# Edge passes: one-hot builds and accumulator adds interleaved on the Vector engine, with new pipeline lags in all three kinds of pass

A Trainium2 kernel in raw Bass, reviewed for correctness before it was run.

## The reference

~~~python
import numpy as np
import jax
import jax.numpy as jnp
def _softmax(x, axis=-1):
    return jax.nn.softmax(x, axis=axis)
def _gelu(x):
    return jax.nn.gelu(x, approximate=True)
def _silu(x):
    return jax.nn.silu(x)
def _sigmoid(x):
    return jax.nn.sigmoid(x)
def _layernorm(x, axis=-1, eps=1e-05):
    m = jnp.mean(x, axis=axis, keepdims=True)
    v = jnp.var(x, axis=axis, keepdims=True)
    return (x - m) / jnp.sqrt(v + eps)
def _scatter_add(tgt, idx, src, axis=0):
    return tgt.at[idx].add(src)
def _segment_sum(src, seg, n):
    return jax.ops.segment_sum(src, seg, n)
kernel_name = 'mk_gnn_preln_d4_gnn_r8_b04897'
def setup_inputs(seed: int=0):
    np.random.seed(seed)
    _w = jnp.asarray
    def _rec_inputs():
        import jax
        import jax.numpy as jnp
        _gk = jax.random.key(seed)
        x = -0.0001006 + 1 * jax.random.normal(jax.random.fold_in(_gk, 1), (6250, 96), jnp.float32)
        src = jax.random.randint(jax.random.fold_in(_gk, 2), (200000,), 0, 6250, jnp.int32)
        dst = jnp.minimum((6250 * jax.random.uniform(jax.random.fold_in(_gk, 3), (200000,)) ** 2.0).astype(jnp.int32), 49999)
        _o = jnp.argsort(dst, stable=True)
        src = src[_o]
        dst = dst[_o]
        edge_attr_17 = jax.random.uniform(jax.random.fold_in(_gk, 11), (200000, 17), jnp.float32, 0.0, 1)
        edge_attr_32 = 0.000196303 + 1.00016 * jax.random.normal(jax.random.fold_in(_gk, 12), (200000, 32), jnp.float32)
        return (x, src, dst, edge_attr_17, edge_attr_32)
    x, src, dst, edge_attr_17, edge_attr_32 = _rec_inputs()
    def _L0_gnn_setup():
        import jax, jax.numpy as jnp
        import numpy as np
        N_NODES = 6250
        N_EDGES = 100000
        D_IN = 96
        D_OUT = 96
        key = jax.random.key(seed)
        k1, k2, k3, k4 = jax.random.split(key, 4)
        x = jax.random.normal(k1, (N_NODES, D_IN), dtype=jnp.float32)
        edge_index = jax.random.randint(k2, (2, N_EDGES), 0, N_NODES, dtype=jnp.int64)
        W = jax.random.normal(k3, (D_IN, D_OUT), dtype=jnp.float32) * (1.0 / np.sqrt(D_IN))
        b = jax.random.normal(k4, (D_OUT,), dtype=jnp.float32) * 0.01
        return {'x': x, 'edge_index': edge_index, 'W': W, 'b': b}
    _L0_gnn_all = _L0_gnn_setup()
    _L0_gnn_in = {k: v for k, v in _L0_gnn_all.items() if k in ('W', 'b')}
    del _L0_gnn_all
    def _L1_gnn_setup():
        import jax, jax.numpy as jnp
        import numpy as np
        N, E = (6250, 100000)
        ND, ED = (96, 32)
        def _gelu(x):
            return jax.nn.gelu(x, approximate=False)
        key = jax.random.key(seed)
        ks = jax.random.split(key, 16)
        s = lambda fan_in: 1.0 / np.sqrt(fan_in)
        inp = {'x': jax.random.normal(ks[0], (N, ND), jnp.float32), 'edge_index': jax.random.randint(ks[1], (2, E), 0, N, jnp.int32), 'edge_attr': jax.random.normal(ks[2], (E, ED), jnp.float32), 'mW1': jax.random.uniform(ks[3], (ND + ED, ND), jnp.float32, -s(ND + ED), s(ND + ED)), 'mb1': jnp.zeros((ND,), jnp.float32), 'mW2': jax.random.uniform(ks[4], (ND, ND), jnp.float32, -s(ND), s(ND)), 'mb2': jnp.zeros((ND,), jnp.float32), 'gW1': jax.random.uniform(ks[5], (ND + ED, ND), jnp.float32, -s(ND + ED), s(ND + ED)), 'gb1': jnp.zeros((ND,), jnp.float32), 'gW2': jax.random.uniform(ks[6], (ND, 1), jnp.float32, -s(ND), s(ND)), 'gb2': jnp.zeros((1,), jnp.float32), 'uW1': jax.random.uniform(ks[7], (2 * ND, ND), jnp.float32, -s(2 * ND), s(2 * ND)), 'ub1': jnp.zeros((ND,), jnp.float32), 'uW2': jax.random.uniform(ks[8], (ND, ND), jnp.float32, -s(ND), s(ND)), 'ub2': jnp.zeros((ND,), jnp.float32), 'ln_g': jnp.ones((ND,), jnp.float32), 'ln_b': jnp.zeros((ND,), jnp.float32)}
        return inp
    _L1_gnn_all = _L1_gnn_setup()
    _L1_gnn_in = {k: v for k, v in _L1_gnn_all.items() if k in ('mW1', 'mb1', 'mW2', 'mb2', 'gW1', 'gb1', 'gW2', 'gb2', 'uW1', 'ub1', 'uW2', 'ub2', 'ln_g', 'ln_b')}
    del _L1_gnn_all
    def _L2_gnn_setup():
        import jax, jax.numpy as jnp
        import numpy as np
        N = 6250
        E = 100000
        D = 96
        ED = 17
        key = jax.random.key(seed)
        ks = jax.random.split(key, 12)
        x = jax.random.normal(ks[0], (N, D), dtype=jnp.float32)
        edge_index = jax.random.randint(ks[1], (2, E), 0, N, dtype=jnp.int64)
        edge_attr = jax.random.uniform(ks[2], (E, ED), dtype=jnp.float32)
        s = 1.0 / np.sqrt(ED)
        W1 = jax.random.uniform(ks[3], (D, ED), jnp.float32, -s, s)
        b1 = jax.random.uniform(ks[4], (D,), jnp.float32, -s, s)
        s = 1.0 / np.sqrt(D)
        W2 = jax.random.uniform(ks[5], (D, D), jnp.float32, -s, s)
        b2 = jax.random.uniform(ks[6], (D,), jnp.float32, -s, s)
        Ws = jax.random.uniform(ks[7], (D, D), jnp.float32, -s, s)
        bs = jax.random.uniform(ks[8], (D,), jnp.float32, -s, s)
        Wn = jax.random.uniform(ks[9], (D, D), jnp.float32, -s, s)
        bn = jax.random.uniform(ks[10], (D,), jnp.float32, -s, s)
        return {'x': x, 'edge_index': edge_index, 'edge_attr': edge_attr, 'W1': W1, 'b1': b1, 'W2': W2, 'b2': b2, 'Ws': Ws, 'bs': bs, 'Wn': Wn, 'bn': bn}
    _L2_gnn_all = _L2_gnn_setup()
    _L2_gnn_in = {k: v for k, v in _L2_gnn_all.items() if k in ('W1', 'b1', 'W2', 'b2', 'Ws', 'bs', 'Wn', 'bn')}
    del _L2_gnn_all
    def _L3_gnn_setup():
        import jax, jax.numpy as jnp
        import numpy as np
        N_NODES = 6250
        N_EDGES = 100000
        D = 96
        N_LAYERS = 3
        key = jax.random.key(seed)
        ks = jax.random.split(key, 8)
        s = 1.0 / np.sqrt(D)
        x = jax.random.normal(ks[0], (N_NODES, D), dtype=jnp.float32)
        edge_index = jax.random.randint(ks[1], (2, N_EDGES), 0, N_NODES, dtype=jnp.int32)
        W_in = jax.random.normal(ks[2], (D, D), dtype=jnp.float32) * s
        b_in = jnp.zeros((D,), dtype=jnp.float32)
        gcn_W = jax.random.normal(ks[3], (N_LAYERS, D, D), dtype=jnp.float32) * s
        gcn_b = jnp.zeros((N_LAYERS, D), dtype=jnp.float32)
        W_out = jax.random.normal(ks[4], (D, D), dtype=jnp.float32) * s
        b_out = jnp.zeros((D,), dtype=jnp.float32)
        return {'x': x, 'edge_index': edge_index, 'W_in': W_in, 'b_in': b_in, 'gcn_W': gcn_W, 'gcn_b': gcn_b, 'W_out': W_out, 'b_out': b_out}
    _L3_gnn_all = _L3_gnn_setup()
    _L3_gnn_in = {k: v for k, v in _L3_gnn_all.items() if k in ('W_in', 'b_in', 'gcn_W', 'gcn_b', 'W_out', 'b_out')}
    del _L3_gnn_all
    return {'x': x, 'src': src, 'dst': dst, 'edge_attr_17': edge_attr_17, 'edge_attr_32': edge_attr_32, 'L0_gnn_W': _L0_gnn_in['W'], 'L0_gnn_b': _L0_gnn_in['b'], 'L1_gnn_mW1': _L1_gnn_in['mW1'], 'L1_gnn_mb1': _L1_gnn_in['mb1'], 'L1_gnn_mW2': _L1_gnn_in['mW2'], 'L1_gnn_mb2': _L1_gnn_in['mb2'], 'L1_gnn_gW1': _L1_gnn_in['gW1'], 'L1_gnn_gb1': _L1_gnn_in['gb1'], 'L1_gnn_gW2': _L1_gnn_in['gW2'], 'L1_gnn_gb2': _L1_gnn_in['gb2'], 'L1_gnn_uW1': _L1_gnn_in['uW1'], 'L1_gnn_ub1': _L1_gnn_in['ub1'], 'L1_gnn_uW2': _L1_gnn_in['uW2'], 'L1_gnn_ub2': _L1_gnn_in['ub2'], 'L1_gnn_ln_g': _L1_gnn_in['ln_g'], 'L1_gnn_ln_b': _L1_gnn_in['ln_b'], 'L2_gnn_W1': _L2_gnn_in['W1'], 'L2_gnn_b1': _L2_gnn_in['b1'], 'L2_gnn_W2': _L2_gnn_in['W2'], 'L2_gnn_b2': _L2_gnn_in['b2'], 'L2_gnn_Ws': _L2_gnn_in['Ws'], 'L2_gnn_bs': _L2_gnn_in['bs'], 'L2_gnn_Wn': _L2_gnn_in['Wn'], 'L2_gnn_bn': _L2_gnn_in['bn'], 'L3_gnn_W_in': _L3_gnn_in['W_in'], 'L3_gnn_b_in': _L3_gnn_in['b_in'], 'L3_gnn_gcn_W': _L3_gnn_in['gcn_W'], 'L3_gnn_gcn_b': _L3_gnn_in['gcn_b'], 'L3_gnn_W_out': _L3_gnn_in['W_out'], 'L3_gnn_b_out': _L3_gnn_in['b_out']}
def reference(x, src, dst, edge_attr_17, edge_attr_32, L0_gnn_W, L0_gnn_b, L1_gnn_mW1, L1_gnn_mb1, L1_gnn_mW2, L1_gnn_mb2, L1_gnn_gW1, L1_gnn_gb1, L1_gnn_gW2, L1_gnn_gb2, L1_gnn_uW1, L1_gnn_ub1, L1_gnn_uW2, L1_gnn_ub2, L1_gnn_ln_g, L1_gnn_ln_b, L2_gnn_W1, L2_gnn_b1, L2_gnn_W2, L2_gnn_b2, L2_gnn_Ws, L2_gnn_bs, L2_gnn_Wn, L2_gnn_bn, L3_gnn_W_in, L3_gnn_b_in, L3_gnn_gcn_W, L3_gnn_gcn_b, L3_gnn_W_out, L3_gnn_b_out):
    import jax
    import jax.numpy as jnp
    def _L0_gnn_ref(x, edge_index, W, b):
        import jax, jax.numpy as jnp
        import numpy as np
        N_NODES = 6250
        N_EDGES = 100000
        D_IN = 96
        D_OUT = 96
        num_nodes = x.shape[0]
        src, dst = (edge_index[0], edge_index[1])
        messages = x[src] @ W + b
        out = jax.ops.segment_sum(messages, dst, num_segments=num_nodes)
        deg = jax.ops.segment_sum(jnp.ones((dst.shape[0],), dtype=x.dtype), dst, num_segments=num_nodes)
        deg = jnp.clip(deg, 1.0, None)
        return out / deg[:, None]
    def _L1_gnn_ref(x, edge_index, edge_attr, mW1, mb1, mW2, mb2, gW1, gb1, gW2, gb2, uW1, ub1, uW2, ub2, ln_g, ln_b):
        import jax, jax.numpy as jnp
        import numpy as np
        N, E = (6250, 100000)
        ND, ED = (96, 32)
        def _gelu(x):
            return jax.nn.gelu(x, approximate=False)
        src, dst = (edge_index[0], edge_index[1])
        edge_input = jnp.concatenate([x[src], edge_attr], axis=-1)
        messages = _gelu(edge_input @ mW1 + mb1) @ mW2 + mb2
        gates = jax.nn.sigmoid(_gelu(edge_input @ gW1 + gb1) @ gW2 + gb2)
        aggregated = jax.ops.segment_sum(messages * gates, dst, num_segments=x.shape[0])
        combined = jnp.concatenate([x, aggregated], axis=-1)
        update = _gelu(combined @ uW1 + ub1) @ uW2 + ub2
        h = x + update
        mu = jnp.mean(h, axis=-1, keepdims=True)
        var = jnp.mean(jnp.square(h - mu), axis=-1, keepdims=True)
        return (h - mu) * jax.lax.rsqrt(var + 1e-05) * ln_g + ln_b
    def _L2_gnn_ref(x, edge_index, edge_attr, W1, b1, W2, b2, Ws, bs, Wn, bn):
        import jax, jax.numpy as jnp
        import numpy as np
        N = 6250
        E = 100000
        D = 96
        ED = 17
        src, dst = (edge_index[0], edge_index[1])
        h = jax.nn.relu(edge_attr @ W1.T + b1)
        w = h @ W2.T + b2
        msg = w * x[src]
        agg = jax.ops.segment_sum(msg, dst, num_segments=x.shape[0])
        return jax.nn.relu(x @ Ws.T + bs + agg @ Wn.T + bn)
    def _L3_gnn_ref(x, edge_index, W_in, b_in, gcn_W, gcn_b, W_out, b_out):
        import jax, jax.numpy as jnp
        import numpy as np
        N_NODES = 6250
        N_EDGES = 100000
        D = 96
        N_LAYERS = 3
        N = x.shape[0]
        loop = jnp.arange(N, dtype=edge_index.dtype)
        row = jnp.concatenate([edge_index[0], loop])
        col = jnp.concatenate([edge_index[1], loop])
        deg = jax.ops.segment_sum(jnp.ones_like(col, dtype=x.dtype), col, num_segments=N)
        dinv = jnp.where(deg > 0, jax.lax.rsqrt(deg), 0.0)
        norm = (dinv[row] * dinv[col])[:, None]
        def gcn_conv(h, W, b):
            hw = h @ W.T
            msg = norm * hw[row]
            out = jax.ops.segment_sum(msg, col, num_segments=N)
            return out + b
        h = jax.nn.relu(x @ W_in.T + b_in)
        for l in range(N_LAYERS):
            h = h + jax.nn.relu(gcn_conv(h, gcn_W[l], gcn_b[l]))
        return h @ W_out.T + b_out
    edge_index = jnp.stack([src, dst])
    h = jnp.maximum(_layernorm(x, axis=-1), 0.0)
    x = x + _L0_gnn_ref(h, edge_index, L0_gnn_W, L0_gnn_b)
    h = jnp.maximum(_layernorm(x, axis=-1), 0.0)
    x = x + _L1_gnn_ref(h, edge_index, edge_attr_32, L1_gnn_mW1, L1_gnn_mb1, L1_gnn_mW2, L1_gnn_mb2, L1_gnn_gW1, L1_gnn_gb1, L1_gnn_gW2, L1_gnn_gb2, L1_gnn_uW1, L1_gnn_ub1, L1_gnn_uW2, L1_gnn_ub2, L1_gnn_ln_g, L1_gnn_ln_b)
    h = jnp.maximum(_layernorm(x, axis=-1), 0.0)
    x = x + _L2_gnn_ref(h, edge_index, edge_attr_17, L2_gnn_W1, L2_gnn_b1, L2_gnn_W2, L2_gnn_b2, L2_gnn_Ws, L2_gnn_bs, L2_gnn_Wn, L2_gnn_bn)
    h = jnp.maximum(_layernorm(x, axis=-1), 0.0)
    x = x + _L3_gnn_ref(h, edge_index, L3_gnn_W_in, L3_gnn_b_in, L3_gnn_gcn_W, L3_gnn_gcn_b, L3_gnn_W_out, L3_gnn_b_out)
    return x
_drawn_inputs = setup_inputs
def setup_inputs(seed=0):
    import zlib
    import numpy as np
    out = dict(_drawn_inputs(seed))
    spreads = {'L1_gnn_mb1': (0.0, 0.268),
     'L1_gnn_mb2': (0.0, 0.1),
     'L1_gnn_gb1': (0.0, 2.0),
     'L1_gnn_ub1': (0.0, 0.312),
     'L1_gnn_ub2': (0.0, 0.1),
     'L1_gnn_ln_g': (1.0, 0.2),
     'L1_gnn_ln_b': (0.0, 0.1),
     'L3_gnn_b_in': (0.0, 0.1),
     'L3_gnn_gcn_b': (0.0, 0.1),
     'L3_gnn_b_out': (0.0, 0.1)}
    factors = {'edge_attr_32': 2.904,
     'L0_gnn_b': 6.821,
     'L1_gnn_gW1': 8.0,
     'L1_gnn_gW2': 8.0,
     'L2_gnn_bs': 3.592,
     'L2_gnn_bn': 3.707}
    for name, (base, spread) in spreads.items():
        noise = np.random.default_rng([zlib.crc32(name.encode()), seed]).standard_normal(out[name].shape)
        drawn = base * np.exp(spread * noise) if base else spread * noise
        out[name] = jnp.asarray(drawn.astype(out[name].dtype))
    for name, factor in factors.items():
        out[name] = (out[name] * factor).astype(out[name].dtype)
    return out
~~~

## The kernel before

This version passed the check below.

Parts that the change does not touch are left out, as marked.

~~~python
import numpy as np
import concourse.bass as bass
from concourse import mybir
from contextlib import ExitStack
F32 = mybir.dt.float32
I32 = mybir.dt.int32
ALU = mybir.AluOpType
ACT = mybir.ActivationFunctionType
AX = mybir.AxisListType
SP, PE, DVE, POOL, ACTE = (mybir.EngineType.SP, mybir.EngineType.PE, mybir.EngineType.DVE,
                           mybir.EngineType.Pool, mybir.EngineType.Activation)
P = 128
N, D, E = 6250, 96, 200000
EA, EB = 32, 17
NB = -(-N // P)
NP = NB * P
FULL = N // P
REST = N - FULL * P
SC = 16
COLS = -(-(-(-E // P)) // SC) * SC
LAST = E - (P - 1) * COLS
assert 0 < LAST <= COLS and LAST % SC == 0
G = 4
GPI = 6
TILES = (COLS * P + NB * (P - 1)) // P
TURNS = -(-TILES // (G * GPI))
Q = TURNS * GPI
T = Q * G
SLOTS = T * P
R_A, R_ONE_A, R_B, R_ONE_B = 0, EA, EA + 1, EA + 1 + EB
R_SRC, R_LANE = R_ONE_B + 1, R_ONE_B + 2
RW = R_LANE + 1
KA, KB = EA + 1, EB + 1
GB = 7
GS = NB // GB
EPS = 1e-5
class Signal:
    def __init__(self, ctx, nc, name):
        self.sem = ctx.enter_context(nc.semaphore(name))
        self.n = 0
def chain(eng, sig, ins):
    ins.then_inc(sig.sem, 1)
    sig.n += 1
    eng.wait_ge(sig.sem, sig.n)
def turns(eng, stages):
    def turn(i):
        for s in range(GPI):
            for work, lag in stages:
                q = i * GPI + (s - lag)
                if isinstance(i, int) and not 0 <= q < Q:
                    continue
                work(q, i if s >= lag else i - 1, (s - lag) % GPI)
    turn(0)
    with eng.Fori(1, TURNS) as i:
        turn(i)
    turn(TURNS)
def wait_past(eng, sem, base, q):
    if isinstance(q, int) and q <= 0:
        return
    eng.wait_ge(sem, base + q)
def graph_kernel(nc, x_in, src_in, dst_in, e17, e32, w):
    out_h = w["out"]
    top = ExitStack()
    with top:
        def sem(name):
            return Signal(top, nc, name)
        def sbuf(name, shape, dt=F32, ctx=top):
            return ctx.enter_context(nc.sbuf_tensor(name, shape, dt))
        rec_h = nc.dram_tensor("edge_records", (SLOTS, RW), F32, kind="Internal").ap()
        tab_h = nc.dram_tensor("node_rows", (NP, D), F32, kind="Internal").ap()
        tab2_h = nc.dram_tensor("node_rows_wide", (NP, 2 * D), F32, kind="Internal").ap()
        rec_groups = rec_h.rearrange("(q p j) w -> q p (j w)", p=P, j=G)
        tab_v = tab_h.rearrange("(b p) d -> p b d", p=P)
        tab2_v = tab2_h.rearrange("(b p) d -> p b d", p=P)
        x = sbuf("x", [P, NB, D])
        h = sbuf("h", [P, NB, D])
        accT = sbuf("accT", [D + 1, NP])
        src_all = sbuf("src_all", [P, T], I32)
        lane_all = sbuf("lane_all", [P, T])
        tile_col = sbuf("tile_col", [1, T], I32)
        rdeg = sbuf("rdeg", [P, NB])
        dinv = sbuf("dinv", [P, NB])
        iota = sbuf("iota", [P, P])
        ident = sbuf("ident", [P, P])
        s_sum = sbuf("s_sum", [P, NB])
# ... lines 86 to 89 left out
        w1n = sbuf("w1n", [D, 2 * D])
        w1e = sbuf("w1e", [KA, 2 * D])
        w2m = sbuf("w2m", [D + 1, D])
        gw2 = sbuf("gw2", [P, D])
# ... lines 94 to 116 left out
        steps_up = sem("steps_up")
        columns = sem("columns")
        filled = sem("filled")
        pattern = sem("pattern")
# ... lines 121 to 137 left out
        scatter_go = sem("scatter_go")
        rec_ready = [sem(f"rec_ready{k}") for k in range(GPI)]
        gather_go = sem("gather_go")
        passed_t = sem("passed_t")
        passed_v = sem("passed_v")
        gathered = [sem(f"gathered{k}") for k in range(GPI)]
        fields = sem("fields")
        hot = sem("hot")
        summed = sem("summed")
        added = sem("added")
        attrT = sem("attrT")
        attrT_kept = sem("attrT_kept")
        edge_mm = sem("edge_mm")
        edge_used = sem("edge_used")
        edge_act = sem("edge_act")
        edge_mm2 = sem("edge_mm2")
        logits = sem("logits")
        gate_ready = sem("gate_ready")
        gate1 = sem("gate1")
        def dyn(start, n):
            return bass.ds(start, n)
        sort_ctx = ExitStack()
        with sort_ctx:
            def tmp(name, shape, dt=F32):
                return sbuf(name, shape, dt, sort_ctx)
            dst_i = tmp("dst_i", [P, COLS], I32)
            src_i = tmp("src_i", [P, COLS], I32)
# ... lines 165 to 184 left out
            FK = 12
# ... lines 186 to 190 left out
            PC = T // 4
            assert T % 4 == 0 and PC <= 512 and T % FK == 0
            with nc.psum_tensor("ps_sort", [P, 6, 512], F32) as ps, nc.Block("sort") as block:
                @block.sync
# ... lines 195 to 209 left out
                def _(a):
# ... lines 211 to 236 left out
                    for dst, src in loads:
                        a.dma_start(dst, src).then_inc(stored.sem, 16)
                    a.wait_ge(stored.sem, 16 * len(loads))
                    stored.n = 16 * len(loads)
                @block.gpsimd
# ... lines 242 to 255 left out
                MADE = 8
                @block.vector
                def _(v):
# ... lines 259 to 276 left out
                    with v.Fori(0, NB) as b:
                        v.tensor_scalar(mask[:, :], blk_f[:, :], iota[:, dyn(b, 1)], None, ALU.is_equal,
                                        ALU.add, accum_out=count[:, dyn(b, 1)]).then_inc(vec.sem, 1)
                        v.wait_ge(vec.sem, n0 + b + 1)
                    vec.n = n0 + NB
# ... lines 282 to 297 left out
                    v.tensor_copy(diag[:, :], diag[:, :]).then_inc(steps_up.sem, 1)
                    v.wait_ge(columns.sem, 1)
                    for c in range(4):
                        chain(v, vec, v.tensor_scalar(tile_col[:, c * PC:(c + 1) * PC], ps[0:1, 2 + c, 0:PC],
                                                      -float(P), None, ALU.add))
                    n0 = vec.n
                    with v.Fori(0, NB) as b:
                        v.tensor_scalar(mask[:, :], blk_f[:, :], iota[:, dyn(b, 1)], None,
                                        ALU.is_equal).then_inc(vec.sem, 1)
                        v.wait_ge(vec.sem, n0 + b * 3 + 1)
                        v.tensor_tensor_scan(rank[:, :], ones_c[:, :], mask[:, :], offs[:, dyn(b, 1)],
                                             ALU.mult, ALU.add).then_inc(vec.sem, 1)
                        v.wait_ge(vec.sem, n0 + b * 3 + 2)
                        v.sem_inc(passed_v.sem, 1)
# ... lines 312 to 326 left out
                def _(pe):
# ... lines 328 to 333 left out
                    for c in range(4):
                        last = pe.matmul(ps[0:1, 2 + c, 0:PC], block_w[:, :], tile_no[:, c * PC:(c + 1) * PC],
                                         start=True, stop=True)
                    last.then_inc(columns.sem, 1)
            HC = SC // 2
            with nc.Block("scatter") as block:
                a_rows = e32[0:(P - 1) * COLS, :].rearrange("(p j) c -> p j c", j=COLS)
                b_rows = e17[0:(P - 1) * COLS, :].rearrange("(p j) c -> p j c", j=COLS)
                LT = LAST // SC
                ST = COLS // SC
# ... lines 344 to 350 left out
                def _(sp):
                    def load(i, k, last):
# ... lines 353 to 355 left out
                        for st, rows, flat in ((st_a, a_rows, e32), (st_b, b_rows, e17)):
                            sp.dma_start(st[0:96, k], rows[0:96, dyn(col, HC), :]).then_inc(stage_in[k].sem, 16)
                            sp.dma_start(st[96:P - 1, k],
                                         rows[96:P - 1, dyn(col, HC), :]).then_inc(stage_in[k].sem, 16)
                            if last:
                                sp.dma_start(st[P - 1:P, k].rearrange("p j c -> p (j c)"),
# ... lines 362 to 380 left out
                def _(v):
                    v.sem_inc(packed_b.sem, 2)
                    n0 = vec.n
                    def body(i, k):
# ... lines 385 to 389 left out
                        v.tensor_copy(rec[:, k, :, R_LANE], lane_f[:, cols])
                        v.tensor_copy(slot_ring[:, k, :], slot_i[:, cols]).then_inc(packed_b.sem, 1)
                    both(v, body)
                @block.gpsimd
                def _(g):
                    def body(i, k):
# ... lines 396 to 398 left out
                        for j in range(HC):
                            g.indirect_dma_start(
                                out=rec_h, out_offset=bass.IndirectOffsetOnAxis(ap=slot_ring[:, k, j:j + 1], axis=0),
                                in_=rec[:, k, j, :], in_offset=None).then_inc(scattered[k].sem, 16)
                    both(g, body)
                    for k in range(2):
# ... lines 405 to 411 left out
        with nc.Block("ones") as block:
# ... lines 413 to 417 left out
            def _(v):
                v.tensor_tensor(wsT[D:D + 1, :], wsT[D:D + 1, :], bn_row[D:D + 1, :], ALU.add).then_inc(vec.sem, 1)
                vec.n += 1
                v.tensor_scalar(half_gb2[:, :], gb2[:, :], 0.5, None, ALU.mult).then_inc(vec.sem, 1)
                vec.n += 1
                v.wait_ge(vec.sem, vec.n)
        def rows_bc(t):
            return t[:, :].unsqueeze(2).to_broadcast([P, NB, D])
        def norm_steps(block, src, dst, sq, finish, n_done=1):
            @block.vector
            def _(v):
                chain(v, vec, v.reduce_sum(s_sum[:, :], src[:, :, :], AX.X))
                chain(v, vec, v.tensor_scalar(s_sum[:, :], s_sum[:, :], 1.0 / D, None, ALU.mult))
                chain(v, centred, v.tensor_tensor(dst[:, :, :], src[:, :, :], rows_bc(s_sum), ALU.subtract))
                v.wait_ge(squared.sem, centred.n)
                chain(v, vec, v.reduce_sum(s_var[:, :], sq[:, :, :], AX.X))
                chain(v, variance, v.tensor_scalar(s_var[:, :], s_var[:, :], 1.0 / D, EPS, ALU.mult, ALU.add))
                v.wait_ge(deviated.sem, centred.n)
                chain(v, vec, v.reciprocal(s_rstd[:, :], s_std[:, :]))
# ... lines 437 to 445 left out
        def norm_relu(table):
            with nc.Block() as block, nc.sbuf_tensor(nc_name("sq"), [P, NB, D], F32) as sq:
                def finish(v):
                    chain(v, normed, v.scalar_tensor_tensor(out=h[:, :, :], in0=h[:, :, :], scalar=0.0,
                                                            in1=rows_bc(s_rstd), op0=ALU.max, op1=ALU.mult))
                norm_steps(block, x, h, sq, finish)
                @block.gpsimd
                def _(g):
                    g.memset(accT[:, :], 0.0).then_inc(made.sem, 1)
                if table:
                    @block.sync
# ... lines 457 to 462 left out
        def nc_name(s):
            names[0] += 1
            return f"{s}_{names[0]}"
        def transpose_nodes(src, dstT):
            with nc.psum_tensor(nc_name("psT"), [P, 2, 4, P], F32) as ps, nc.Block() as block:
# ... lines 468 to 479 left out
                def _(a):
                    with a.Fori(0, GS) as s:
                        a.wait_ge(turned.sem, s + (t0 + 1))
                        a.activation(dstT[0:D, dyn(s * (GB * P), GB * P)], flat[0:D, 0:GB * P],
                                     ACT.Copy).then_inc(turned_kept.sem, 1)
                turned.n += GS
                turned_kept.n += GS
        def node_product(terms, width, reader, use_scalar=False, extra=None):
            per = 1 if width > P else 4
            banks = -(-GB // (2 if width > P else 4))
            pitch = 512 // (2 if width > P else 4)
            with nc.psum_tensor(nc_name("psN"), [P, banks * 512 // pitch, pitch], F32) as ps, \
                    nc.Block() as block:
                p0, k0 = product.n, product_kept.n
                @block.tensor
                def _(pe):
                    for s in range(GS):
                        pe.wait_ge(product_kept.sem, s + k0)
                        for j in range(GB):
                            for n, (rowsT, k, wt) in enumerate(terms):
                                last = pe.matmul(ps[:, j, 0:width], rowsT[0:k, (s * GB + j) * P:(s * GB + j + 1) * P], wt,
                                                 start=(n == 0), stop=(n == len(terms) - 1))
                        last.then_inc(product.sem, 1)
                reader(block, ps, p0)
# ... lines 504 to 507 left out
        def edge_pass(kind, table, width, first=False):
            recs = kind != "copy" or first
            ctx = ExitStack()
            with ctx:
                def tmp(name, shape, dt=F32):
                    return sbuf(nc_name(name), shape, dt, ctx)
                def psum(name, shape):
                    return ctx.enter_context(nc.psum_tensor(nc_name(name), shape, F32))
                gw = width + 1 if first else width
                M = D + 1 if (first or kind == "gated") else D
                rows = tmp("rows", [P, GPI, G, gw])
                hots = tmp("hots", [P, 2, G, P])
                ps_sum = psum("ps_sum", [P, 2, G, P])
                if recs:
                    ring = tmp("rec_ring", [P, GPI, G * RW])
                    ring_v = ring[:, :, :].rearrange("p s (j w) -> p s j w", j=G)
                else:
                    idx_ring = tmp("idx_ring", [P, GPI, G], I32)
                if kind == "gated":
                    ps_t = psum("ps_t", [P, 2, 512])
                    ps_e = psum("ps_e", [P, 2, 2, 512])
                    aT = tmp("aT", [KA, 2, 512])
                    act_ring = tmp("act_ring", [P, 3, G, 2, D + 1])
                    z = tmp("z", [P, 3, G])
                    th = tmp("th", [P, 3, G])
                    gate = tmp("gate", [P, 3, G])
                if kind == "filter":
                    ps_t = psum("ps_t", [P, 2, 512])
                    ps_e = psum("ps_e", [P, 2, 512])
                    ps_w = psum("ps_w", [P, 2, G, P])
                    aT = tmp("aT", [KB, 2, 512])
                    hid = tmp("hid", [D + 1, 2, 512])
                    msg = tmp("msg", [P, 3, G, D])
                base = {s: s.n for s in (rec_ready + gathered + [gather_go, fields, hot, summed, added,
                                                                attrT, attrT_kept, edge_mm, edge_used, edge_act,
                                                                edge_mm2, logits, gate_ready, gate1])}
                rows_used = summed if kind == "copy" else edge_used
                block = ctx.enter_context(nc.Block())
                def past(eng, sig, q):
                    wait_past(eng, sig.sem, base[sig], q)
                @block.sync
                def _(sp):
                    def load(q, turn, r):
                        past(sp, rows_used, q - (GPI - 1))
                        if recs:
                            if first:
                                past(sp, fields, q - (GPI - 1))
                            src = rec_groups[dyn(q, 1), :, :].rearrange("o p w -> (o p) w")
                            sp.dma_start(ring[:, r, :], src).then_inc(rec_ready[r].sem, 16)
                        else:
                            sp.dma_start(idx_ring[:, r, :], src_all[:, dyn(q * G, G)]).then_inc(rec_ready[r].sem, 16)
                    turns(sp, [(load, 0)])
                @block.gpsimd
                def _(g):
                    if first:
                        g.memset(rows[:, :, :, D:D + 1], 1.0).then_inc(made.sem, 1)
                    if kind == "gated":
                        g.memset(act_ring[:, :, :, 0, D:D + 1], 1.0).then_inc(made.sem, 1)
                    if kind == "filter":
                        g.memset(hid[D:D + 1, :, :], 1.0).then_inc(made.sem, 1)
                    def gather(q, turn, r):
                        g.wait_ge(rec_ready[r].sem, base[rec_ready[r]] + (turn + 1) * 16)
                        g.sem_inc(gather_go.sem, 1)
                        for j in range(G):
                            idx = ring_v[:, r, j, R_SRC:R_SRC + 1].bitcast(I32) if recs else idx_ring[:, r, j:j + 1]
                            g.indirect_dma_start(
                                out=rows[:, r, j, 0:width], out_offset=None, in_=table,
                                in_offset=bass.IndirectOffsetOnAxis(ap=idx, axis=0)).then_inc(gathered[r].sem, 16)
                    turns(g, [(gather, 0)])
                made.n += 1 if (first or kind != "copy") else 0
                def rows_in(eng, turn, r):
                    eng.wait_ge(gathered[r].sem, base[gathered[r]] + (turn + 1) * (16 * G))
                def make_hots(v, q, turn, r, lag):
                    if first:
                        past(v, fields, q + 1)
                    past(v, summed, q - 1)
                    for j in range(G):
                        lane = lane_all[:, dyn(q * G + j, 1)]
                        if kind == "gated":
                            last = v.tensor_scalar(hots[:, r % 2, j, :], iota[:, :], lane, gate[:, r % 3, j:j + 1],
                                                   ALU.is_equal, ALU.mult)
                        else:
                            last = v.tensor_scalar(hots[:, r % 2, j, :], iota[:, :], lane, None, ALU.is_equal)
                    last.then_inc(hot.sem, 1)
                def sum_targets(pe, q, turn, r, what):
                    past(pe, hot, q + 1)
                    past(pe, added, (q - 1) * G)
                    for j in range(G):
                        last = pe.matmul(ps_sum[0:M, r % 2, j, :], what(r, j), hots[:, r % 2, j, :],
                                         start=True, stop=True)
                    last.then_inc(summed.sem, 1)
                def add_sums(v, q, turn, r):
                    cols = nc.values_load_multi_w_load_instructions(
                        tile_col[0:1, dyn(q * G, G)], [DVE], min_val=0, max_val=(NB - 1) * P,
                        skip_runtime_bounds_check_because="columns of the blocks, at most the last block's")[1]
                    past(v, summed, q + 1)
                    for j in range(G):
                        past(v, added, q * G + j)
                        acc = accT[0:M, dyn(cols[j], P)]
                        v.tensor_tensor(acc, acc, ps_sum[0:M, r % 2, j, :], ALU.add).then_inc(added.sem, 1)
                def transposes(pe, q, turn, r, c0, kk):
                    pe.wait_ge(rec_ready[r].sem, base[rec_ready[r]] + (turn + 1) * 16)
                    past(pe, attrT_kept, q - 1)
                    pe.sem_inc(passed_t.sem, 1)
                    for j in range(G):
                        last = pe.transpose(ps_t[0:kk, r % 2, j * P:(j + 1) * P], ring_v[:, r, j, c0:c0 + kk],
                                            ident[:, :])
                    last.then_inc(attrT.sem, 1)
                def keep_attrT(a, q, turn, r, kk, free):
                    past(a, attrT, q + 1)
                    past(a, free, q - 1)
                    a.activation(aT[:, r % 2, :], ps_t[0:kk, r % 2, :], ACT.Copy).then_inc(attrT_kept.sem, 1)
                if kind == "copy":
                    @block.tensor
                    def _(pe):
                        def work(q, turn, r):
                            rows_in(pe, turn, r)
                            sum_targets(pe, q, turn, r, lambda r, j: rows[:, r, j, 0:M])
                        if first:
                            pe.wait_ge(made.sem, made.n)
                        turns(pe, [(work, 0)])
                    @block.vector
                    def _(v):
                        turns(v, [(lambda q, t, r: make_hots(v, q, t, r, 0), 0),
                                  (lambda q, t, r: add_sums(v, q, t, r), 1)])
                    if first:
                        @block.scalar
                        def _(a):
                            def keep(q, turn, r):
                                a.wait_ge(rec_ready[r].sem, base[rec_ready[r]] + (turn + 1) * 16)
                                a.activation(src_all[:, dyn(q * G, G)], ring_v[:, r, :, R_SRC].bitcast(I32), ACT.Copy)
                                a.activation(lane_all[:, dyn(q * G, G)], ring_v[:, r, :, R_LANE],
                                             ACT.Copy).then_inc(fields.sem, 1)
                            turns(a, [(keep, 0)])
                if kind == "gated":
                    @block.tensor
                    def _(pe):
                        pe.wait_ge(made.sem, made.n)
                        def edge_part(q, turn, r):
                            past(pe, attrT_kept, q + 1)
                            past(pe, edge_used, q - 1)
                            for j in range(G):
                                last = pe.matmul(ps_e[:, r % 2, j // 2, (j % 2) * 2 * D:(j % 2 + 1) * 2 * D],
                                                 aT[:, r % 2, j * P:(j + 1) * P], w1e[:, :], start=True, stop=True)
                            last.then_inc(edge_mm.sem, 1)
                        turns(pe, [(lambda q, t, r: transposes(pe, q, t, r, R_A, KA), 0), (edge_part, 1),
                                   (lambda q, t, r: sum_targets(pe, q, t, r,
                                                                lambda r, j: act_ring[:, r % 3, j, 0, :]), 3)])
                    @block.scalar
                    def _(a):
                        def gelu(q, turn, r):
                            past(a, edge_used, q + 1)
                            v4 = act_ring[:, r % 3, :, :, 0:D].rearrange("p j a d -> p (j a) d")
                            a.activation(v4, v4, ACT.Gelu).then_inc(edge_act.sem, 1)
                        def tanh(q, turn, r):
                            past(a, logits, q + 1)
                            past(a, gate1, q - 2)
                            a.activation(th[:, r % 3, :], z[:, r % 3, :], ACT.Tanh, bias=half_gb2[:, 0:1],
                                         scale=0.5).then_inc(gate_ready.sem, 1)
                        turns(a, [(lambda q, t, r: keep_attrT(a, q, t, r, KA, edge_mm), 0), (gelu, 1), (tanh, 2)])
                    @block.vector
                    def _(v):
                        def combine(q, turn, r):
                            rows_in(v, turn, r)
                            past(v, edge_mm, q + 1)
                            past(v, summed, q - 2)
                            for c in range(2):
                                last = v.tensor_tensor(
                                    act_ring[:, r % 3, 2 * c:2 * c + 2, :, 0:D].rearrange("p j a d -> p (j a) d"),
                                    ps_e[:, r % 2, c, 0:4 * D].rearrange("p (j d) -> p j d", d=D),
                                    rows[:, r, 2 * c:2 * c + 2, :].rearrange("p j (a d) -> p (j a) d", d=D), ALU.add)
                            last.then_inc(edge_used.sem, 1)
                        def dots(q, turn, r):
                            past(v, edge_act, q + 1)
                            for j in range(G):
                                last = v.tensor_tensor_reduce(out=act_ring[:, r % 3, j, 1, 0:D], in0=act_ring[:, r % 3, j, 1, 0:D],
                                                              in1=gw2[:, :], scale=1.0, scalar=0.0, op0=ALU.mult,
                                                              op1=ALU.add, accum_out=z[:, r % 3, j:j + 1])
                            last.then_inc(logits.sem, 1)
                        def hot_gated(q, turn, r):
                            past(v, gate_ready, q + 1)
                            v.tensor_scalar(gate[:, r % 3, :], th[:, r % 3, :], 1.0, None, ALU.add).then_inc(gate1.sem, 1)
                            past(v, gate1, q + 1)
                            make_hots(v, q, turn, r, 3)
                        turns(v, [(lambda q, t, r: add_sums(v, q, t, r), 4), (combine, 1), (dots, 2), (hot_gated, 3)])
                if kind == "filter":
                    @block.tensor
                    def _(pe):
                        pe.wait_ge(made.sem, made.n)
                        def layer1(q, turn, r):
                            past(pe, attrT_kept, q + 1)
                            past(pe, edge_act, q - 1)
                            pe.matmul(ps_e[0:D, r % 2, :], w17[:, :], aT[:, r % 2, :], start=True,
                                      stop=True).then_inc(edge_mm.sem, 1)
                        def layer2(q, turn, r):
                            past(pe, edge_act, q + 1)
                            past(pe, edge_used, q - 1)
                            for j in range(G):
                                last = pe.matmul(ps_w[:, r % 2, j, 0:D], hid[:, r % 2, j * P:(j + 1) * P], w2w[:, :],
                                                 start=True, stop=True)
                            last.then_inc(edge_mm2.sem, 1)
                        turns(pe, [(lambda q, t, r: transposes(pe, q, t, r, R_B, KB), 0), (layer1, 1), (layer2, 2),
                                   (lambda q, t, r: sum_targets(pe, q, t, r, lambda r, j: msg[:, r % 3, j, :]), 3)])
                    @block.scalar
                    def _(a):
                        def relu(q, turn, r):
                            past(a, edge_mm, q + 1)
                            past(a, edge_mm2, q - 1)
                            a.activation(hid[0:D, r % 2, :], ps_e[0:D, r % 2, :], ACT.Relu).then_inc(edge_act.sem, 1)
                        turns(a, [(lambda q, t, r: keep_attrT(a, q, t, r, KB, edge_mm), 0), (relu, 1)])
                    @block.vector
                    def _(v):
                        def times(q, turn, r):
                            rows_in(v, turn, r)
                            past(v, edge_mm2, q + 1)
                            past(v, summed, q - 2)
                            v.tensor_tensor(msg[:, r % 3, :, :], ps_w[:, r % 2, :, 0:D], rows[:, r, :, :],
                                            ALU.mult).then_inc(edge_used.sem, 1)
                        turns(v, [(lambda q, t, r: add_sums(v, q, t, r), 4), (times, 2),
                                  (lambda q, t, r: make_hots(v, q, t, r, 3), 3)])
                for s in rec_ready:
                    s.n += 16 * TURNS
                for s in gathered:
                    s.n += 16 * G * TURNS
                for s in (gather_go, hot, summed):
                    s.n += Q
                added.n += T
                if first:
                    fields.n += Q
                if kind != "copy":
                    for s in (attrT, attrT_kept, edge_mm, edge_used, edge_act):
                        s.n += Q
                if kind == "filter":
                    edge_mm2.n += Q
                if kind == "gated":
                    for s in (logits, gate_ready, gate1):
                        s.n += Q
        made.n = 10
        blocks_of = lambda t, s: t[:, dyn(s * GB, GB), :]
        part_bc = lambda t, s: t[:, dyn(s * GB, GB)].unsqueeze(2).to_broadcast([P, GB, D])
        def vector_reader(steps, n_chain):
            def reader(block, ps, p0):
                @block.vector
                def _(v):
# ... lines 752 to 762 left out
                    vec.n = v0 + n_chain * GS
            return reader
        def store(view, src):
            with nc.Block() as block:
# ... lines 767 to 772 left out
        made.n += 1
        edge_pass("copy", tab_h, D, first=True)
        def mean_update(v, s, ps, link):
            link(v.tensor_copy(part2[:, :], ps[:, 0:GB, D]))
            link(v.tensor_scalar(dinv[:, dyn(s * GB, GB)], part2[:, :], 1.0, None, ALU.add))
            link(v.tensor_scalar(part2[:, :], part2[:, :], 1.0, None, ALU.max))
            link(v.reciprocal(rdeg[:, dyn(s * GB, GB)], part2[:, :]))
            link(v.tensor_tensor(part[:, :, :], ps[:, 0:GB, 0:D], part_bc(rdeg, s), ALU.mult))
            return v.tensor_tensor(blocks_of(x, s), blocks_of(x, s), part[:, :, :], ALU.add)
        node_product([(accT, D + 1, w0[:, :])], D + 1, vector_reader(mean_update, 5))
        with nc.Block() as block:
            @block.scalar
# ... lines 785 to 795 left out
        def keep_wide(block, ps, p0):
# ... lines 797 to 804 left out
            def _(sp):
                k0, s0 = product_kept.n, stored.n
                with sp.Fori(0, GS) as s:
                    sp.wait_ge(product_kept.sem, s + (k0 + 1))
                    sp.dma_start(tab2_v[:, dyn(s * GB, GB), :], wide[:, :, :]).then_inc(stored.sem, 16)
                stored.n += 16 * GS
                sp.wait_ge(stored.sem, stored.n)
        node_product([(hT, D, w1n[:, :])], 2 * D, keep_wide)
        edge_pass("gated", tab2_h, 2 * D)
        with nc.psum_tensor("ps_agg", [P, 2, 512], F32) as ps_a, nc.psum_tensor("ps_hid", [P, 2, 512], F32) as ps_b, \
                nc.psum_tensor("ps_upd", [P, 8, P], F32) as ps_c, nc.Block() as block:
# ... lines 816 to 821 left out
            def _(pe):
                with pe.Fori(0, GS) as s:
                    col = s * (GB * P)
                    pe.wait_ge(turned_kept.sem, s + tk0)
                    for n, (lo, hi) in enumerate(cuts):
                        last = pe.matmul(ps_a[0:D, n, 0:hi - lo], w2m[:, :], accT[:, dyn(col + lo, hi - lo)],
                                         start=True, stop=True)
                    last.then_inc(turned.sem, 1)
                    pe.wait_ge(turned_kept.sem, s + (tk0 + 1))
                    pe.wait_ge(hidden_kept.sem, s + hk0)
                    for n, (lo, hi) in enumerate(cuts):
                        pe.matmul(ps_b[0:D, n, 0:hi - lo], u1x[:, :], hT[0:D, dyn(col + lo, hi - lo)],
                                  start=True, stop=False)
                        last = pe.matmul(ps_b[0:D, n, 0:hi - lo], u1a[:, :], aggT[:, lo:hi], start=False, stop=True)
# ... lines 836 to 851 left out
            def _(v):
                with v.Fori(0, GS) as s:
                    v.wait_ge(product.sem, s + (p0 + 1))
                    v.tensor_tensor(blocks_of(h, s), blocks_of(h, s), ps_c[:, 0:GB, 0:D], ALU.add)\
                        .then_inc(product_kept.sem, 1)
            for sig in (turned, turned_kept, hidden, hidden_kept, product, product_kept):
                sig.n += GS
        def over_d(t):
            return t[:, :].unsqueeze(1).to_broadcast([P, NB, D])
        with nc.Block() as block, nc.sbuf_tensor("sq_l1", [P, NB, D], F32) as sq:
            def finish(v):
                chain(v, vec, v.tensor_tensor(h[:, :, :], h[:, :, :], rows_bc(s_rstd), ALU.mult))
                chain(v, vec, v.tensor_tensor(h[:, :, :], h[:, :, :], over_d(lng), ALU.mult))
                chain(v, vec, v.tensor_tensor(h[:, :, :], h[:, :, :], over_d(lnb), ALU.add))
                chain(v, vec, v.tensor_tensor(x[:, :, :], x[:, :, :], h[:, :, :], ALU.add))
            norm_steps(block, h, h, sq, finish)
        norm_relu(True)
# ... lines 869 to 871 left out
        def relu_add(v, s, ps, link):
            return v.scalar_tensor_tensor(out=blocks_of(x, s), in0=ps[:, 0:GB, 0:D], scalar=0.0,
                                          in1=blocks_of(x, s), op0=ALU.max, op1=ALU.add)
        node_product([(hT, D + 1, wsT[:, :]), (accT, D, wnT[:, :])], D, vector_reader(relu_add, 0))
        norm_relu(False)
        made.n += 1
# ... lines 878 to 908 left out
_TURNED = ("L2_gnn_W1", "L2_gnn_W2", "L2_gnn_Ws", "L2_gnn_Wn", "L3_gnn_W_in", "L3_gnn_W_out")
_COLUMN = ("L1_gnn_ub1",)
def kernel(**inputs):
# ... lines 912 to 917 left out
    for name, value in inputs.items():
# ... lines 919 to 931 left out
        aps[name] = nc.dram_tensor(f"in_{name}", a.shape, _mybir.dt.from_np(a.dtype), kind="ExternalInput").ap()
    aps["out"] = nc.dram_tensor("out_x", (N, D), _mybir.dt.float32, kind="ExternalOutput").ap()
# ... lines 934 to 937 left out
~~~

## The change

Each add into `accT` waits for the add before it, so four in a row leave the Vector engine idle between them. The change merges `make_hots` and `add_sums` into `hots_and_adds`, which places one independent one-hot build between consecutive adds. `turns` now accepts a stage with two lags, so one call receives the newer tile group for the one-hots and the older one for the adds. The lags of the gated and filter pipelines are moved so that the sums and gates each stage waits for were issued a step earlier.

~~~diff
--- before.py
+++ after.py
@@ -42,15 +42,21 @@
     ins.then_inc(sig.sem, 1)
     sig.n += 1
     eng.wait_ge(sig.sem, sig.n)
 def turns(eng, stages):
+    def place(i, s, lag):
+        q = i * GPI + (s - lag)
+        if isinstance(i, int) and not 0 <= q < Q:
+            return None
+        return q, i if s >= lag else i - 1, (s - lag) % GPI
     def turn(i):
         for s in range(GPI):
-            for work, lag in stages:
-                q = i * GPI + (s - lag)
-                if isinstance(i, int) and not 0 <= q < Q:
-                    continue
-                work(q, i if s >= lag else i - 1, (s - lag) % GPI)
+            for work, *lags in stages:
+                places = [place(i, s, lag) for lag in lags]
+                if len(places) > 1 and any(places):
+                    work(*places)
+                elif places[0]:
+                    work(*places[0])
     turn(0)
     with eng.Fori(1, TURNS) as i:
         turn(i)
     turn(TURNS)
@@ -576,36 +582,46 @@
                     turns(g, [(gather, 0)])
                 made.n += 1 if (first or kind != "copy") else 0
                 def rows_in(eng, turn, r):
                     eng.wait_ge(gathered[r].sem, base[gathered[r]] + (turn + 1) * (16 * G))
-                def make_hots(v, q, turn, r, lag):
-                    if first:
-                        past(v, fields, q + 1)
-                    past(v, summed, q - 1)
+                def hots_and_adds(v, with_hots, with_adds):
+                    if with_adds:
+                        qa, _, ra = with_adds
+                        cols = nc.values_load_multi_w_load_instructions(
+                            tile_col[0:1, dyn(qa * G, G)], [DVE], min_val=0, max_val=(NB - 1) * P,
+                            skip_runtime_bounds_check_because="columns of the blocks, at most the last block's")[1]
+                        past(v, summed, qa + 1)
+                    if with_hots:
+                        q, _, r = with_hots
+                        if first:
+                            past(v, fields, q + 1)
+                        if kind == "gated":
+                            past(v, gate_ready, q + 1)
+                            v.tensor_scalar(gate[:, r % 3, :], th[:, r % 3, :], 1.0, None,
+                                            ALU.add).then_inc(gate1.sem, 1)
+                            past(v, gate1, q + 1)
+                        past(v, summed, q - 1)
                     for j in range(G):
-                        lane = lane_all[:, dyn(q * G + j, 1)]
-                        if kind == "gated":
-                            last = v.tensor_scalar(hots[:, r % 2, j, :], iota[:, :], lane, gate[:, r % 3, j:j + 1],
-                                                   ALU.is_equal, ALU.mult)
-                        else:
-                            last = v.tensor_scalar(hots[:, r % 2, j, :], iota[:, :], lane, None, ALU.is_equal)
-                    last.then_inc(hot.sem, 1)
+                        if with_hots:
+                            lane = lane_all[:, dyn(q * G + j, 1)]
+                            if kind == "gated":
+                                last = v.tensor_scalar(hots[:, r % 2, j, :], iota[:, :], lane,
+                                                       gate[:, r % 3, j:j + 1], ALU.is_equal, ALU.mult)
+                            else:
+                                last = v.tensor_scalar(hots[:, r % 2, j, :], iota[:, :], lane, None, ALU.is_equal)
+                            if j == G - 1:
+                                last.then_inc(hot.sem, 1)
+                        if with_adds:
+                            past(v, added, qa * G + j)
+                            acc = accT[0:M, dyn(cols[j], P)]
+                            v.tensor_tensor(acc, acc, ps_sum[0:M, ra % 2, j, :], ALU.add).then_inc(added.sem, 1)
                 def sum_targets(pe, q, turn, r, what):
                     past(pe, hot, q + 1)
                     past(pe, added, (q - 1) * G)
                     for j in range(G):
                         last = pe.matmul(ps_sum[0:M, r % 2, j, :], what(r, j), hots[:, r % 2, j, :],
                                          start=True, stop=True)
                     last.then_inc(summed.sem, 1)
-                def add_sums(v, q, turn, r):
-                    cols = nc.values_load_multi_w_load_instructions(
-                        tile_col[0:1, dyn(q * G, G)], [DVE], min_val=0, max_val=(NB - 1) * P,
-                        skip_runtime_bounds_check_because="columns of the blocks, at most the last block's")[1]
-                    past(v, summed, q + 1)
-                    for j in range(G):
-                        past(v, added, q * G + j)
-                        acc = accT[0:M, dyn(cols[j], P)]
-                        v.tensor_tensor(acc, acc, ps_sum[0:M, r % 2, j, :], ALU.add).then_inc(added.sem, 1)
                 def transposes(pe, q, turn, r, c0, kk):
                     pe.wait_ge(rec_ready[r].sem, base[rec_ready[r]] + (turn + 1) * 16)
                     past(pe, attrT_kept, q - 1)
                     pe.sem_inc(passed_t.sem, 1)
@@ -627,10 +643,9 @@
                             pe.wait_ge(made.sem, made.n)
                         turns(pe, [(work, 0)])
                     @block.vector
                     def _(v):
-                        turns(v, [(lambda q, t, r: make_hots(v, q, t, r, 0), 0),
-                                  (lambda q, t, r: add_sums(v, q, t, r), 1)])
+                        turns(v, [(lambda new, old: hots_and_adds(v, new, old), 0, 1)])
                     if first:
                         @block.scalar
                         def _(a):
                             def keep(q, turn, r):
@@ -651,9 +666,9 @@
                                                  aT[:, r % 2, j * P:(j + 1) * P], w1e[:, :], start=True, stop=True)
                             last.then_inc(edge_mm.sem, 1)
                         turns(pe, [(lambda q, t, r: transposes(pe, q, t, r, R_A, KA), 0), (edge_part, 1),
                                    (lambda q, t, r: sum_targets(pe, q, t, r,
-                                                                lambda r, j: act_ring[:, r % 3, j, 0, :]), 3)])
+                                                                lambda r, j: act_ring[:, r % 3, j, 0, :]), 4)])
                     @block.scalar
                     def _(a):
                         def gelu(q, turn, r):
                             past(a, edge_used, q + 1)
@@ -663,9 +678,9 @@
                             past(a, logits, q + 1)
                             past(a, gate1, q - 2)
                             a.activation(th[:, r % 3, :], z[:, r % 3, :], ACT.Tanh, bias=half_gb2[:, 0:1],
                                          scale=0.5).then_inc(gate_ready.sem, 1)
-                        turns(a, [(lambda q, t, r: keep_attrT(a, q, t, r, KA, edge_mm), 0), (gelu, 1), (tanh, 2)])
+                        turns(a, [(lambda q, t, r: keep_attrT(a, q, t, r, KA, edge_mm), 0), (gelu, 2), (tanh, 3)])
                     @block.vector
                     def _(v):
                         def combine(q, turn, r):
                             rows_in(v, turn, r)
@@ -683,14 +698,9 @@
                                 last = v.tensor_tensor_reduce(out=act_ring[:, r % 3, j, 1, 0:D], in0=act_ring[:, r % 3, j, 1, 0:D],
                                                               in1=gw2[:, :], scale=1.0, scalar=0.0, op0=ALU.mult,
                                                               op1=ALU.add, accum_out=z[:, r % 3, j:j + 1])
                             last.then_inc(logits.sem, 1)
-                        def hot_gated(q, turn, r):
-                            past(v, gate_ready, q + 1)
-                            v.tensor_scalar(gate[:, r % 3, :], th[:, r % 3, :], 1.0, None, ALU.add).then_inc(gate1.sem, 1)
-                            past(v, gate1, q + 1)
-                            make_hots(v, q, turn, r, 3)
-                        turns(v, [(lambda q, t, r: add_sums(v, q, t, r), 4), (combine, 1), (dots, 2), (hot_gated, 3)])
+                        turns(v, [(lambda new, old: hots_and_adds(v, new, old), 4, 5), (combine, 2), (dots, 3)])
                 if kind == "filter":
                     @block.tensor
                     def _(pe):
                         pe.wait_ge(made.sem, made.n)
@@ -706,9 +716,9 @@
                                 last = pe.matmul(ps_w[:, r % 2, j, 0:D], hid[:, r % 2, j * P:(j + 1) * P], w2w[:, :],
                                                  start=True, stop=True)
                             last.then_inc(edge_mm2.sem, 1)
                         turns(pe, [(lambda q, t, r: transposes(pe, q, t, r, R_B, KB), 0), (layer1, 1), (layer2, 2),
-                                   (lambda q, t, r: sum_targets(pe, q, t, r, lambda r, j: msg[:, r % 3, j, :]), 3)])
+                                   (lambda q, t, r: sum_targets(pe, q, t, r, lambda r, j: msg[:, r % 3, j, :]), 4)])
                     @block.scalar
                     def _(a):
                         def relu(q, turn, r):
                             past(a, edge_mm, q + 1)
@@ -722,10 +732,9 @@
                             past(v, edge_mm2, q + 1)
                             past(v, summed, q - 2)
                             v.tensor_tensor(msg[:, r % 3, :, :], ps_w[:, r % 2, :, 0:D], rows[:, r, :, :],
                                             ALU.mult).then_inc(edge_used.sem, 1)
-                        turns(v, [(lambda q, t, r: add_sums(v, q, t, r), 4), (times, 2),
-                                  (lambda q, t, r: make_hots(v, q, t, r, 3), 3)])
+                        turns(v, [(lambda new, old: hots_and_adds(v, new, old), 3, 5), (times, 3)])
                 for s in rec_ready:
                     s.n += 16 * TURNS
                 for s in gathered:
                     s.n += 16 * G * TURNS
~~~

## The check

The check is the build for the chip, then a run in the instruction-level simulator with its race detector on. The run must end, and the outputs must be finite and agree with the reference within bounds. The ways it can end:

A. it passes
B. a data race: two accesses to the same memory (SBUF, PSUM or DRAM) that nothing orders, a PSUM bank conflict among them
C. a semaphore race: a wait that different increments can meet, or an increment or clear that is not ordered with a wait and can change what the wait sees
D. deadlock or hang: instructions wait on each other for ever, whether the build finds the cycle, the simulator stops, or the run times out
E. NaN or inf turns up in an output or on the way
F. wrong values: finite, but they differ from the reference by more than the check allows
G. a read of memory that was never written or still holds another tile's data, or an access out of bounds
H. the build refuses the kernel: no space, an operand or instruction that the hardware rules do not allow, or a check of the builder such as low-precision accumulation
I. the chip stops the program with an error

## The review, before the run

Sizes: COLS = 1568, TILES = 1616, TURNS = 68, Q = 408, T = 1632. GPI is 6, so `r % 2` and `r % 3` follow q. The largest lag is 5, so the single tail turn drains every stage.

**`turns`.** A stage with two lags runs when either place is valid, and `hots_and_adds` tests each for None. One-lag stages behave as before. Each group still gets one hot increment and four added increments, so `hot.n += Q` and `added.n += T` hold.

**Copy pass.** At step t, Vector waits for sum t-1, then builds hots t and adds t-1.
- PE's sum t-1 needs hots t-1 and the adds through t-3, both from earlier steps, so there is no cycle.
- `past(v, summed, q - 1)` guards the two-slot `hots`.
- `past(pe, added, (q - 1) * G)` guards the two `ps_sum` banks.

**Gated pass (Vector 4/5, 2, 3; ACT 0, 2, 3; PE 0, 1, 4).**
- Hots t-4 need tanh t-4 from ACT step t-1, which needs dots t-4 from Vector step t-1.
- Adds t-5 need PE step t-1. Combine t-2 needs `edge_part` t-2, also PE step t-1. There is no cycle.
- `act_ring` has three slots. Combine q waits for `summed >= q-2`, so tile q-3 has been read.
- PE's read of `act_ring` is ordered through `hot`, because the hots wait on `gate_ready`, which follows logits and gelu.
- `z`, `th` and `gate` keep their guards. `ps_e` is guarded by `edge_used`.

**Adds.** `past(v, added, qa * G + j)` still stands before every add, so aliasing columns remain ordered. `cols` is loaded before its first use, and the number of loads is unchanged.

**Loads and gathers.** In the gated and filter passes `load` waits for `edge_used >= q-5`. That implies the transposes and gathers of tile q-6 are done, so `rec_ring`, `rows` and the per-slot semaphores are safe.

**Filter pass (Vector hots 3, adds 5, times 3; PE 0, 1, 2, 4).** This place deserves the least trust.
- `times` writes `msg[:, r % 3, :, :]` and increments `edge_used`.
- `sum_targets` reads `msg` but waits only on `hot` and `added`.
- Before the change, times had lag 2 and hots lag 3. `hot` for q therefore came after times q in Vector order, and the hot wait covered `msg`.
- Now both have lag 3 and `hots_and_adds` is listed first, so `hot` for q is signalled before times q is issued.

In steady state another wait covers it. Sum q runs at PE step q+4, after `layer2` of q+2. That layer2 executes `past(pe, edge_used, q - 1)` with its own q, which is `edge_used >= q+1` and includes times q.

The tail has no such layer2. Sum 406 runs in turn 68 at s = 2, where layer2 would be group 408 and `place` returns None.
- The last layer2, 407, waited for `edge_used >= 406`, which covers times only through 405.
- Sum 406 waits for `hot >= 407` and `added >= 1620`.
- Vector meets both in turn 68 at s = 1, with hots 406 and adds 404. Only after these does it issue times 406.
- PE may therefore read `msg` slot 1 while Vector writes it, and no semaphore orders the two.
- Sum 407 has the same gap: it waits for `hot >= 408` and `added >= 1624`, both met before times 407.

The Trainium skill's architecture overview says engines are independent and only semaphores order them, so PE's position in the program gives nothing here. Groups 406 and 407 lie above TILES and hold only padding, so the values may well agree. The unordered accesses remain, and the race detector is on.

**Other suspicions.** Filter deadlock is closed: times t-3 needs layer2 t-3 from PE step t-1, and that needs times t-5. `msg` reuse is guarded by `past(v, summed, q - 2)`. PSUM allocation, shapes and dtypes do not change. Register pressure rises a little, because the four `cols` now live across the lane offsets.

Chances: A 7%, B 85%, C 2%, D 2%, E 0.5%, F 1.5%, G 0.5%, H 1%, I 0.5%.

Forecast: B

## The result

The version failed with a data race.

~~~text
RaceCondition: Single-core race (core 0)
READ(msg_32) without proper synchronization with prior op WRITE(msg_32) which is DVE instruction #15772, but this READ is only synchronized with DVE instructions through #15771.
Prior Instruction I-5506 : DVE TensorTensor wait:S[summed]>=1220 out=[dt.float32@msg_32_set+384:[[1152, 128], [1, 384]]] in=[dt.float32@ps_w_29_set:[[1024, 128], [128, 4], [1, 96]], dt.float32@rows_23_set+1536:[[2304, 128], [1, 384]]] op=AluOpType.mult  update:S[edge_used]++1
Current Instruction I-4730 :  PE Matmult wait:S[added]>=4884 out=[dt.float32@ps_sum_25_set:[[1024, 96], [1, 128]]] in=[dt.float32@hots_24_set:[[1024, 128], [1, 128]], dt.float32@msg_32_set+384:[[1152, 128], [1, 96]]] start_tensor_calc=True stop_tensor_calc=True tile_size=(128, 128) tile_position=(0, 0) 
~~~

## The repair

A later version passed the same check. Against the failing version:

~~~diff
--- before.py
+++ after.py
@@ -727,19 +727,19 @@
                         turns(a, [(lambda q, t, r: keep_attrT(a, q, t, r, KB, edge_mm), 0), (relu, 1)])
                     @block.vector
                     def _(v):
                         def times(q, turn, r):
                             rows_in(v, turn, r)
                             past(v, edge_mm2, q + 1)
                             past(v, summed, q - 2)
                             v.tensor_tensor(msg[:, r % 3, :, :], ps_w[:, r % 2, :, 0:D], rows[:, r, :, :],
                                             ALU.mult).then_inc(edge_used.sem, 1)
-                        turns(v, [(lambda new, old: hots_and_adds(v, new, old), 3, 5), (times, 3)])
+                        turns(v, [(lambda new, old: hots_and_adds(v, new, old), 4, 5), (times, 3)])
                 for s in rec_ready:
                     s.n += 16 * TURNS
                 for s in gathered:
                     s.n += 16 * G * TURNS
                 for s in (gather_go, hot, summed):
                     s.n += Q
                 added.n += T
                 if first:
                     fields.n += Q
~~~

## Why

**The lines.** The fault lies in the stage list of the filter pass: `turns(v, [(lambda new, old: hots_and_adds(v, new, old), 3, 5), (times, 3)])`. `times` writes `msg[:, r % 3, :, :]` on the Vector engine and increments `edge_used`. On the PE, `sum_targets` reads `msg`, but its only waits are `past(pe, hot, q + 1)` and `past(pe, added, (q - 1) * G)`. It never waits for `edge_used`.

Before the change `times` had lag 2 and the one-hots lag 3. `times` of group q was thus issued a step before the one-hots of q, and the wait on `hot` also covered `msg`. After the change both have lag 3 and `hots_and_adds` stands first in the list. The increment of `hot` for q now comes before `times` of q is issued.

**Why most groups escape.** The sum of q runs in PE step q+4. In the same step, earlier in the list, `layer2` works on group q+2 and executes `past(pe, edge_used, q - 1)` with its own q, which asks for q+1 increments. That includes `times` of q. The ordering is borrowed from another stage, and it lasts only while that stage has a group to work on.

**Why the tail does not.** Q is 408, so the last `layer2` is that of group 407, in turn 68 at s = 1. It covers `times` through group 405. The sum of 406 runs in turn 68 at s = 2, where `layer2` would be group 408 and `place` returns None.

**The message fits this group.** Two earlier passes add 2 × 408 to `summed` and 2 × 1632 to `added`.
- The write waits for `summed` >= 1220. That is 816 + 404, so `past(v, summed, q - 2)` gives q = 406.
- The read waits for `added` >= 4884. That is 3264 + 1620, so `past(pe, added, (q - 1) * G)` also gives q = 406.
- Both accesses are at `msg_32_set+384`, slot 1 of three, and 406 mod 3 is 1.

In turn 68 at s = 1 the Vector engine issues the one-hots of 406 between the adds of 404, then `times` of 406. The last add of 404 brings `added` to 1620 above its base, exactly what the PE waits for. Between that add and the write the code places nothing but the waits of `times`. This agrees with the read being synchronised through #15771 while the write is #15772.

**The repair.** Its one changed line moves the one-hots from lag 3 to lag 4 and leaves `times` at 3. `times` of q is again issued one step before the one-hots of q, in the tail as well as in the loop. A PE that has seen `hot` at q+1 is therefore behind `times` of q. The order between writer and reader is restored, so this is a cure and does not merely quiet the check. The sum stage stays at lag 4, so the PE now waits for one-hots built in the same step, as the gated pass does. The repair contains no unrelated line.

A direct `edge_used` wait in the filter's sum would also supply the missing order (not run).

**Not settled.** The message names one pair. By the same count the sum of 407 has the same gap, but no message shows it. Nor does the failing run show whether the output would have differed.

## On a chip

The accesses are unordered on a chip too, since the skill's overview says engines run independently and synchronise only through semaphores: the PE could read stale or half-written messages in slot 1. Whether the output would change is open, because groups 406 and 407 lie past `TILES` and the code that fills their records is left out above; one-hots that are all zero would hide finite stale data.

## The review in hindsight

The review forecast the right letter and named the pair the tool reported: `times` of 406 against the sum of 406. The deciding step was to ask which wait carries `msg` to the PE. Having found that `layer2` of q+2 supplies it by accident, the review then asked whether that holds where the pipeline drains: "The tail has no such layer2."

Stopping at "In steady state another wait covers it" would have led to a forecast of a pass. Its count of `added >= 1620` for group 406 matches the tool's wait on `added`, and the tool's wait on `summed` gives the same group. No real flaw is found; its remark that the last groups are only padding rests on arithmetic, since the fill code is not shown, and it drew no more from it than that the values may agree.

## What to carry to other kernels

When stage lags change in a software pipeline, list for every buffer the wait that orders its reader behind its writer, and check that the signal is still issued after the write. A semaphore raised by another instruction covers a buffer only while something orders that instruction behind the write: in this filter pass the issue order on the Vector engine, for `act_ring` in the gated pass a chain of waits. If the order turns out to come from another stage's wait, count out the first and last turns separately, because there that stage may have no group and its wait disappears.
